# A change to a kernel

A Trainium2 kernel in raw Bass. Each change is traced through the code before it is run; then its result is given, and at the end why.

## The inputs

The reference program's inputs, by name, type and shape:

~~~text
L0_attn_a_x: float32 [2, 1024, 128]
L0_attn_a_Wq_w: float32 [128, 128]
L0_attn_a_Wq_b: float32 [128]
L0_attn_a_Wk_w: float32 [128, 128]
L0_attn_a_Wk_b: float32 [128]
L0_attn_a_Wv_w: float32 [128, 128]
L0_attn_a_Wv_b: float32 [128]
L0_attn_a_Wo_w: float32 [128, 128]
L0_attn_a_Wo_b: float32 [128]
L0_attn_b_norm_weight: float32 [128]
L0_attn_b_w_q: float32 [128, 128]
L0_attn_b_w_k: float32 [128, 128]
L0_attn_b_w_v: float32 [128, 128]
L0_attn_b_w_f: float32 [128, 128]
L0_attn_b_gnorm_weight: float32 [128]
L0_attn_b_w_o: float32 [128, 128]
L0_ffn_Wqkv: float32 [6, 128, 3072]
L0_ffn_q_scale: float32 [6, 64]
L0_ffn_k_scale: float32 [6, 64]
L0_ffn_Wo: float32 [6, 1024, 128]
L0_ffn_ln_g: float32 [6, 128]
L0_ffn_ln_b: float32 [6, 128]
L0_ffn_W1: float32 [6, 128, 682]
L0_ffn_b1: float32 [6, 682]
L0_ffn_W2: float32 [6, 341, 128]
L0_ffn_b2: float32 [6, 128]
~~~

## The kernel

This version passes the check below. Parts that the changes do not touch are left out, as marked.

~~~python
from contextlib import ExitStack
import concourse.bass as bass
from concourse import mybir
F32 = mybir.dt.float32
BF16 = mybir.dt.bfloat16
F32R = mybir.dt.float32r
ALU = mybir.AluOpType
ACT = mybir.ActivationFunctionType
AX = mybir.AxisListType
P = 128
B, T, D = 2, 1024, 128
N = B * T
CH = 512
# ... lines 14 to 17 left out
DEPTH, HEADS, DH, WIN = 6, 16, 64, 32
INNER = HEADS * DH
PAIRS = HEADS // 2
BLK = 64
NB = CH // BLK
KEYS = BLK + WIN
QK_SCALE = 8.0
FI = int(D * 4 * 2 / 3)
FT = -(-FI // P)
# ... lines 27 to 39 left out
SS_SCALE = 2.0 ** 16
SS_EPS = 1e-24 * SS_SCALE
SS_BACK = 8 * 0.6931471805599453
ONE = 1
def pipelined(eng, per, count, lag, slot, peel_last=False):
    def run(it, first=False, end=False):
        for j in range(lag if end else per):
            def unit(k, j=j):
                back, jj = divmod(j - k, per)
                if (first and back < 0) or (end and back >= 0):
                    return None
                return it + back, jj
# ... lines 52 to 59 left out
def hybrid_kernel(nc, w, c, out):
# ... lines 61 to 66 left out
    with ctx:
        ps = ctx.enter_context(nc.psum_tensor("ps", [P, 8 * CH], F32))
        bank = [ps[:, k * CH:(k + 1) * CH] for k in range(8)]
# ... lines 70 to 74 left out
        jmean = sb("jmean", [P, P])
# ... lines 76 to 82 left out
        def cs(k):
            return slice(k * CH, (k + 1) * CH)
# ... lines 85 to 93 left out
        def ln_act(act, n, after=None):
# ... lines 95 to 122 left out
        ln_eps = sb("ln_eps", [P, 1])
        ss_eps = sb("ss_eps", [P, 1])
# ... lines 125 to 151 left out
        S = stack_semaphores(sem)
# ... lines 153 to 183 left out
def stage_a(nc, w, c, sem, bank, wide, xT, y, ident, identb, ln_pe, ln_act, ln_dve, cs, ln_call, cen, sqr, rstd,
# ... lines 185 to 195 left out
    def step_at(x):
        m, i = divmod(x, STEPS)
        c_, j = (0, i) if i < 4 else (1, i - 4)
        q0 = max(P * j, CH * c_)
        return m, c_, j, q0, CH * (c_ + 1)
    def is_diag(x):
        _, c_, j, _, _ = step_at(x)
# ... lines 203 to 232 left out
    with ExitStack() as st:
# ... lines 234 to 237 left out
        bias = sb("a_bias", [P, 4])
# ... lines 239 to 251 left out
        oT = sb("a_oT", [P, T])
# ... lines 253 to 264 left out
        st_mm, exp_done, mask_done, pv_mm, oz_cp = (sem("a_st_mm"), sem("a_exp_done"), sem("a_mask_done"),
# ... lines 266 to 280 left out
        with nc.Block() as block:
# ... lines 282 to 303 left out
            def _(pe):
# ... lines 305 to 333 left out
                def turned_scores(x, e):
                    m, c_, j, q0, q1 = step_at(x)
# ... lines 336 to 344 left out
                def values(x):
                    m, c_, j, q0, q1 = step_at(x)
# ... lines 347 to 417 left out
            def _(act):
# ... lines 419 to 452 left out
                for x in range(LAST):
                    m, c_, j, q0, q1 = step_at(x)
# ... lines 455 to 483 left out
            def _(dve):
# ... lines 485 to 493 left out
                for g in range(GS):
                    for t in turns(g):
# ... lines 496 to 532 left out
                        else:
                            xs = xT[:, n * T:(n + 1) * T]
# ... lines 535 to 543 left out
def stack(rep, ln_call, S, nc, w, c, bank, wide, xT, y, ident, identb, jmean, ln_eps, ss_eps, ss_back,
          ln_pe, ln_act, ln_dve, norm_done, cs, cen, sqr):
    with ExitStack() as st:
        def sb(name, shape, dt=F32):
            return st.enter_context(nc.sbuf_tensor(f"b{rep}_{name}", shape, dt))
        PAD = BLK
        xs = sb("xs", [P, N])
        rot = sb("rot", [P, 4, T])
        band = sb("band", [P, 2, 4 * KEYS], BF16)
        head_of = sb("head_of", [P, 32])
        take = sb("take", [P, 4, P], F32R)
        minus_hi = sb("minus_hi", [P, 1])
        wqkv = sb("wqkv", [P, 3, PAIRS, P])
        wo = sb("wo", [P, PAIRS, P])
        qks = sb("qks", [P, 2, DEPTH])
        lng = sb("lng", [P, 2])
        w1 = sb("w1", [P, 2, FT * P])
        w2 = sb("w2", [P, FT, P])
        b1 = sb("b1", [P, 2, FT])
        b2 = sb("b2", [P, 1])
        sq = sb("sq", [P, 4, CH])
        rn = sb("rn", [P, CH])
        rhi = sb("rhi", [P, CH], F32R)
        rsp = sb("rsp", [P, CH], F32R)
        roll = sb("roll", [P, 12 * CH + PAD + T])
        prc = roll[:, 0:8 * CH].rearrange("p (r i c) -> p r i c", r=4, i=2)
        prs = roll[:, 8 * CH:12 * CH].rearrange("p (r i c) -> p r i c", r=2, i=2)
        kr = roll[:, 12 * CH:12 * CH + PAD + T]
# ... lines 572 to 574 left out
        prob = sb("prob", [P, 4, NB, P])
        nmx = sb("nmx", [P, 2, NB])
        ssm = sb("ssm", [P, 2, NB])
        rinv = sb("rinv", [P, 2, NB])
        pT = sb("pT", [P, 2, 4, P])
        oT = sb("oT", [P, 2, CH])
        hid = sb("hid", [P, FT, CH])
        fin, gel = cen[:, 0, :], cen[:, 1:1 + FT, :]
        fsq, frs = sqr[:, 2, :], sqr[:, 3, :]
        L0 = DEPTH * rep
        FIRST = 2
        PER = 2 * 2 * PAIRS
        HALF = PER // 2
        FLAG = HALF + 3
        FSTEPS = 6
# ... lines 590 to 593 left out
        def um(u):
            return PER * (L0 + u[0]) + u[1], u[1] % 4
        def twos(u):
            return PER // 2 * (L0 + u[0]) + u[1] // 2
# ... lines 598 to 601 left out
        def pair(u):
            return u[1] % HALF // 2
        def chunk(u):
            return 2 * (u[1] // HALF) + u[1] % 2
        def ending(u):
            return isinstance(u[0], int) and u[0] == DEPTH - 1 and u[1] >= HALF
        def ffn(u):
            if u is None or ending(u) or u[1] % HALF >= 2 * FSTEPS:
                return None, None, None
            which, step = divmod(u[1] % HALF, FSTEPS)
            k = 2 * (u[1] // HALF) + which
            return step, k, NC * (L0 + u[0]) + k
        def ffn_out(u):
            if u is None or ending(u) or u[1] % HALF not in (FSTEPS, 2 * FSTEPS):
                return None, None
            k = 2 * (u[1] // HALF) + u[1] % HALF // FSTEPS - 1
            return k, NC * (L0 + u[0]) + k
        UALL, CEND = PER * (L0 + DEPTH), NC * (L0 + DEPTH - 1) + 2
        more = prc[:, :, :, :].rearrange("p a b c -> p (a b) c")
        end_fin, end_fsq, end_frs = (fin, sqr[:, 0, :]), (fsq, sqr[:, 1, :]), (frs, sq[:, 0, :])
        end_gel, end_hid = (gel, sq[:, 1:1 + FT, :]), (hid[:, :, :], more[:, 0:FT, :])
        end_mean, end_var, end_out = (0, 1), (2, 4), (0, 2)
        end_g, end_a = ((5, 6, 0), (1, 5, 6)), ((7, 3, 2), (4, 7, 3))
        def closes(u):
            return pair(u) == PAIRS - 1
        def shifted(k):
            lo = k * CH + (k * CH % T == 0)
            return ((xs[0:BLK, cs(k)], y[0:BLK, cs(k)]),
                    (xs[BLK:P, lo:(k + 1) * CH], y[BLK:P, lo - 1:(k + 1) * CH - 1]))
        with nc.Block() as block:
            @block.sync
            def _(sp):
# ... lines 634 to 636 left out
                def load_wo(li, p, sp=sp):
                    sp.dma_start(wo[:, p, :], w["L0_ffn_Wo"][li, p * P:(p + 1) * P, :]).then_inc(S["wo_ld"], 16)
# ... lines 639 to 641 left out
                for dst, src in ((rot[:, :, :], c["rot"]), (band[:, :, :], c["band"]), (head_of[:, :], c["head_of"]),
                                 (prs[:, 0, 0, :].rearrange("p (s f) -> p s f", s=4), c["take"]),
# ... lines 644 to 648 left out
                sp.wait_ge(S["wqkv_ld"], ONE + 16 * (PAIRS * L0 + FIRST))
# ... lines 650 to 653 left out
                def slot(j, unit, sp=sp):
                    a, b, e = unit(0), unit(1), unit(5)
                    if e and closes(e) and not ending(e):
                        C = NC * (L0 + e[0]) + chunk(e)
                        sp.wait_ge(S["y_add"], ONE + um(e)[0] + 1)
                        sp.wait_ge(S["fin_done"], ONE + 32 * C)
                        for to, frm in shifted(chunk(e)):
                            sp.dma_start(to, frm).then_inc(S["fin_done"], 16)
                    if b:
                        U, r = um(b)
                        if r % 2:
                            g, at = group(b)[0], 4 * (r // 2)
                            sp.wait_ge(S["va_cp"], ONE + U + 1)
                            sp.wait_ge(S["vs_ld"], ONE + 16 * (U - 1))
                            sp.dma_start(vs[0:BLK, g, :, at:at + 4, :], va[BLK:P, g, :, at:at + 4, :]).then_inc(S["vs_ld"], 16)
                            sp.dma_start(vs[BLK:P, g, :, at:at + 4, :], va[0:BLK, g, :, at + 1:at + 5, :]).then_inc(S["vs_ld"], 16)
                        if b[1] > HALF and r == 3 and not (isinstance(b[0], int) and b[0] == DEPTH - 1):
                            sp.wait_ge(S["va_mm"], ONE + U + 1)
                            sp.wait_ge(S["wqkv_ld"], ONE + 16 * (PAIRS * (L0 + b[0] + 1) + pair(b) - 1))
                            load_qkv(b[0] + 1, pair(b) - 1)
                            load_qkv(b[0] + 1, pair(b))
                    if e:
                        U, r = um(e)
                        if e[1] > HALF and e[1] % 2 and not (isinstance(e[0], int) and e[0] == DEPTH - 1):
                            sp.wait_ge(S["wo_mm"], ONE + U + 1)
                            sp.wait_ge(S["wo_ld"], ONE + 16 * (PAIRS * (L0 + e[0] + 1) + pair(e)))
                            load_wo(e[0] + 1, pair(e))
                    if a and HALF <= j < HALF + 3:
# ... lines 682 to 684 left out
                        for i in range(2):
                            ffw.append((w1[:, i, 0:FI], w[f + "W1"][li, :, i * FI:(i + 1) * FI]))
                        for dst, nm in ((lng[:, 0:1], "ln_g"), (lng[:, 1:2], "ln_b"), (b2[:, 0:1], "b2")):
                            ffw.append((dst, w[f + nm][li, :].rearrange("(p a) -> p a", a=1)))
                        for h in range(2):
                            for i in range(FT):
                                n = P if i < FT - 1 else FR
                                ffw.append((b1[0:n, h, i:i + 1], w[f + "b1"][li, h * FI + i * P:h * FI + i * P + n]
                                            .rearrange("(p a) -> p a", a=1)))
                        ffw.append((w2[:, 0:FT - 1, :], w[f + "W2"][li, 0:(FT - 1) * P, :].rearrange("(i p) d -> p i d", p=P)))
                        ffw.append((w2[0:FR, FT - 1, :], w[f + "W2"][li, (FT - 1) * P:FI, :]))
                        if j == HALF and not (isinstance(li, int) and li == 0):
                            sp.wait_ge(S["y_done"], ONE + NC * (L0 + li))
                        for dst, src in ffw[5 * (j - HALF):5 * (j - HALF) + 5]:
                            sp.dma_start(dst, src).then_inc(S["ffw_ld"], 16)
                    if a:
                        U, r = um(a)
                        sp.wait_ge(S["pk_done"], ONE + U + 1)
                        if b:
                            sp.wait_ge(S["add_done"], ONE + um(b)[0] + 1)
# ... lines 705 to 708 left out
                    g = unit(FLAG)
                    ok, OC = ffn_out(g)
                    if ok is not None and not (isinstance(g[0], int) and g[0] == DEPTH - 1):
                        sp.wait_ge(S["y_done"], ONE + OC + 1)
                        sp.wait_ge(S["xin_done"], ONE + 16 * (2 * OC + 8))
                        for to, frm in shifted(ok):
# ... lines 715 to 717 left out
            def _(pool):
# ... lines 719 to 721 left out
                for t in (w1[:, :, :], w2[:, :, :], b1[:, :, :], kr[:, 0:PAD], va[:, :, :, 0, :], prob[:, :, :, 0:P - KEYS]):
                    pool.memset(t, 0.0).then_inc(S["zeroed"], 1)
                pool.wait_ge(S["zeroed"], ONE + ZERO * rep + 6)
                for b in range(B):
                    pool.memset(xs[BLK:P, b * T:b * T + 1], 0.0).then_inc(S["zeroed"], 1)
                def slot(j, unit, pool=pool):
                    v, u = unit(1), unit(3)
                    if v:
                        U, r = um(v)
                        pool.wait_ge(S["swap_ld"], ONE + 64 * (U + 1))
                        pool.tensor_tensor(prc[:, r, :, :], prc[:, r, :, :], sws[:, r % 2, :, :], ALU.add)\
                            .then_inc(S["add_done"], 1)
                    if u:
                        U, r = um(u)
                        pool.wait_ge(S["rinv_done"], ONE + U + 1)
                        pool.tensor_tensor(prob[:, r, :, P - KEYS:P], prob[:, r, :, P - KEYS:P],
                                           rinv[:, r % 2, :].rearrange("p (b a) -> p b a", a=1).broadcast_to([P, NB, KEYS]),
                                           ALU.mult).then_inc(S["pn_done"], 1)
                    step, k, C = ffn(unit(FLAG))
                    if step == 5:
                        pool.wait_ge(S["f_acp"], ONE + FT * C + FT)
                        pool.wait_ge(S["f_gelu"], ONE + C + 1)
                        pool.tensor_tensor(hid[:, :, :], hid[:, :, :], gel, ALU.mult).then_inc(S["f_hid"], 1)
                pipelined(pool, PER, DEPTH, LAG, slot)
            @block.tensor
            def _(pe):
# ... lines 748 to 750 left out
                def key_bank_free(u, pe=pe):
                    step, k, C = ffn(u)
                    if step == 0:
                        pe.wait_ge(S["f_cen"], ONE + C + 1)
                    elif step == 1:
                        pe.wait_ge(S["f_lnv"], ONE + C + 1)
                    elif step in (2, 3, 4):
                        pe.wait_ge(S["f_gcp"], ONE + FT * C + step - 1)
                def hidden_bank_free(u, pe=pe):
                    step, k, C = ffn(u)
                    ok, OC = ffn_out(u)
                    if step in (3, 4, 5):
                        pe.wait_ge(S["f_acp"], ONE + FT * C + step - 2)
                    if ok is not None:
                        pe.wait_ge(S["y_done"], ONE + OC + 1)
                def turn(UD, kd, h, pe=pe):
                    pe.wait_ge(S["pt_cp"], ONE + 2 * UD + h)
                    for i in range(4):
                        e, m = divmod(i, 2)
                        t = pe.transpose(bank[6][:, i * P:(i + 1) * P], prob[:, kd, 4 * e + 2 * h + m, :], ident[:, :])
                    t.then_inc(S["t_mm"], 1)
                def mask(kb, pe=pe):
                    for o, e in ((0, 0), (1, 1), (1, 0), (0, 1)):
                        es = slice(e * DH, (e + 1) * DH)
                        pe.matmul(wide[0][o * BLK:(o + 1) * BLK, e * CH:e * CH + 4 * KEYS], identb[es, es],
                                  band[es, 1 if o or kb % 2 else 0, :], start=True, stop=False, skip_group_check=True)
                def values(d, h, pe=pe):
                    UD, kd = um(d)
# ... lines 779 to 785 stand in the diff
                            n = 2 * (2 * h + m) + o
                            v = va[:, g, pr, 1 + 4 * c2 + n // 2, :] if o else vs[:, g, pr, 4 * c2 + n // 2, :]
                            for e in range(2):
                                es = slice(e * DH, (e + 1) * DH)
                                t = pe.matmul(bank[7][es, n * BLK:(n + 1) * BLK], v[:, es],
                                              pT[:, h, 2 * e + m, o * BLK:(o + 1) * BLK],
                                              start=(n == 0), stop=(n == NB - 1), skip_group_check=True)
                    t.then_inc(S["pv_mm"], 1)
                def strips(U, b, pe=pe):
                    pe.wait_ge(S["sqk_done"], ONE + U + 1)
                    pe.wait_ge(S["sqq_done"], ONE + U + 1)
# ... lines 797 to 803 stand in the diff
                    a, p, b, d, e, f, f0 = unit(0), unit(1), unit(2), unit(4), unit(5), unit(FLAG), unit(FLAG + 1)
                    step, fk, C = ffn(f)
                    ok, OC = ffn_out(f)
                    if d:
# ... lines 808 to 813 stand in the diff
                            pe.wait_ge(S["wo_ld"], ONE + 16 * PAIRS * (L0 + 1))
# ... lines 815 to 821 stand in the diff
                        W = wqkv[:, :, pair(a), :]
                        X = xs[:, cs(k)]
                        if isinstance(a[0], int) and a[0] == 0:
                            pe.wait_ge(S["wqkv_ld"], ONE + 16 * (PAIRS * L0 + (FIRST if j < 2 * FIRST else PAIRS)))
                        elif j < HALF and r == 0:
                            pe.wait_ge(S["wqkv_ld"], ONE + 16 * (PAIRS * (L0 + a[0]) + pair(a) + 2))
                        if j % HALF < 2:
                            pe.wait_ge(S["xin_done"], ONE + 16 * (8 * (L0 + a[0]) + 2 * (k + 1)))
# ... lines 830 to 860 stand in the diff
                        pe.sem_inc(S["s_go"], 1)
                        mask(kb)
                        for m in range(4):
                            for o, e2 in ((0, 0), (1, 1), (1, 0), (0, 1)):
                                n = 2 * m + o
                                at = PAD + (kb % 2) * CH + n * BLK - WIN
                                es = slice(e2 * DH, (e2 + 1) * DH)
                                g = pe.matmul(wide[0][o * BLK:(o + 1) * BLK, e2 * CH + m * KEYS:e2 * CH + (m + 1) * KEYS],
# ... lines 869 to 898 stand in the diff
                        p0 = pair(a) - r // 2
                        for t in range(2):
                            at = (2 * (j // HALF) + r // 2) * CH + (2 * (r % 2) + t) * P
                            m = pe.matmul(bank[0][:, 2 * t * P:2 * (t + 1) * P], xs[:, at:at + P], wqkv[:, 2, p0:p0 + 2, :].rearrange("p a f -> p (a f)"),
                                          start=(t == 0), stop=(t == 1), skip_group_check=True)
                        m.then_inc(S["va_mm"], 1)
                pipelined(pe, PER, DEPTH, LAG, slot)
                pe.wait_ge(S["va_cp"], ONE + UALL)
                pe.wait_ge(S["qn_done"], ONE + UALL)
                pe.wait_ge(S["kn_done"], ONE + UALL)
                for n in range(2):
                    if n == 1:
                        pe.wait_ge(S["pk_done"], ONE + UALL)
                        pe.wait_ge(S["f_gcp"], ONE + FT * CEND)
                    pe.wait_ge(S["fin_done"], ONE + 32 * (CEND + n + 1))
                    pe.matmul(bank[end_mean[n]], jmean[:, :], xs[:, cs(2 + n)], start=True, stop=True).then_inc(S["f_mean"], 1)
                pe.wait_ge(S["exp_done"], ONE + UALL)
                pe.wait_ge(S["f_gcp"], ONE + FT * CEND)
                for n in range(2):
                    pe.wait_ge(S["f_sq"], ONE + CEND + n + 1)
                    pe.matmul(bank[end_var[n]], jmean[:, :], end_fsq[n], start=True, stop=True).then_inc(S["f_var"], 1)
# ... lines 920 to 922 left out
                pe.wait_ge(S["y_add"], ONE + UALL)
                for n in range(2):
                    pe.wait_ge(S["f_in"], ONE + CEND + n + 1)
                    for i in range(FT):
                        if n == 0 and i == 2:
                            pe.wait_ge(S["f_cen"], ONE + CEND + 1)
                            pe.wait_ge(S["f_lnv"], ONE + CEND + 1)
                        elif n == 1 and i == 0:
                            pe.wait_ge(S["f_cen"], ONE + CEND + 2)
                            pe.wait_ge(S["f_lnv"], ONE + CEND + 2)
                        elif n == 1:
                            pe.wait_ge(S["f_gcp"], ONE + FT * CEND + i)
                            pe.wait_ge(S["f_acp"], ONE + FT * CEND + i)
                        pe.matmul(bank[end_g[n][i]], w1[:, 1, i * P:(i + 1) * P], end_fin[n], start=True, stop=True)\
                            .then_inc(S["f_g"], 1)
                        pe.matmul(bank[end_a[n][i]], w1[:, 0, i * P:(i + 1) * P], end_fin[n], start=True, stop=True)\
                            .then_inc(S["f_a"], 1)
                pe.wait_ge(S["f_gcp"], ONE + FT * CEND + FT)
                pe.wait_ge(S["f_acp"], ONE + FT * CEND + FT)
                for n in range(2):
                    pe.wait_ge(S["f_hid"], ONE + CEND + n + 1)
                    for i in range(FT):
                        m = pe.matmul(bank[end_out[n]], w2[:, i, :], end_hid[n][:, i, :], start=(i == 0), stop=(i == FT - 1))
                    m.then_inc(S["f_out"], 1)
            @block.scalar
            def _(act):
                ln_act(act, ln_call)
                act.preload_act_table_set("natural_log_exp_and_others")
                def slot(j, unit, act=act):
                    a, p, c_, d, e, f, f0 = unit(0), unit(1), unit(3), unit(4), unit(5), unit(FLAG), unit(FLAG + 1)
                    step, fk, C = ffn(f)
                    before, fk0, C0 = ffn(f0)
                    def turned(h):
                        act.wait_ge(S["t_mm"], ONE + 2 * UD + h + 1)
                        act.activation(pT[:, h, :, :], bank[6].rearrange("p (i q) -> p i q", i=4), ACT.Copy)\
                            .then_inc(S["pt_cp"], 1)
# ... lines 959 to 981 stand in the diff
                        at = 1 + 4 * (rp // 2) + 2 * (rp % 2)
# ... lines 983 to 988 stand in the diff
                    if before == 5:
                        act.preload_act_table_set("natural_log_exp_and_others")
                    if c_:
                        UC, kc = um(c_)
                        act.wait_ge(S["smax_done"], ONE + UC + 1)
                        for i in range(NB):
                            h, m = divmod(i, 4)
# ... lines 996 to 1022 stand in the diff
                def last_shift(n, act=act):
                    act.wait_ge(S["y_add"], ONE + UALL - 1 + n)
                    act.wait_ge(S["va_mm"], ONE + UALL)
                    for to, frm in shifted(2 + n):
                        act.activation(to, frm, ACT.Copy).then_inc(S["fin_done"], 16)
                def last_square(n, act=act):
                    act.wait_ge(S["f_cen"], ONE + CEND + n + 1)
                    act.activation(end_fsq[n], end_fin[n], ACT.Square).then_inc(S["f_sq"], 1)
                def last_rstd(n, act=act):
                    act.wait_ge(S["f_var"], ONE + CEND + n + 1)
                    act.activation(end_frs[n], bank[end_var[n]], ACT.Ln, bias=ln_eps[:, 0:1]).then_inc(S["f_lnv"], 1)
                    act.wait_ge(S["f_lnv"], ONE + CEND + n + 1)
                    act.activation(end_frs[n], end_frs[n], ACT.Exp, scale=-0.5).then_inc(S["f_rstd"], 1)
                def last_in(n, act=act):
                    act.wait_ge(S["f_norm"], ONE + CEND + n + 1)
                    act.activation(end_fin[n], end_fin[n], ACT.Identity, bias=lng[:, 1:2]).then_inc(S["f_in"], 1)
                def last_gate(n, act=act):
                    for i in range(FT):
                        act.wait_ge(S["f_g"], ONE + FT * (CEND + n) + i + 1)
                        act.activation(end_gel[n][:, i, :], bank[end_g[n][i]], ACT.Identity, bias=b1[:, 1, i:i + 1])\
                            .then_inc(S["f_gcp"], 1)
                def last_gelu(n, act=act):
                    act.wait_ge(S["f_gcp"], ONE + FT * (CEND + n) + FT)
# ... lines 1046 to 1061 left out
            def _(dve):
                def shift(k, dve=dve):
                    if k == 0:
                        dve.wait_ge(S["zeroed"], ONE + ZERO * (rep + 1))
                    for to, frm in shifted(k):
                        dve.tensor_copy(to, frm).then_inc(S["xin_done"], 16)
                ln_dve(dve, ln_call, lambda k: xT[:, cs(k)], lambda k: y[:, cs(k)], each=shift)
                dve.wait_ge(S["const_ld"], ONE + 80 * (rep + 1))
                dve.tensor_copy(take[:, :, :], prs[:, 0, 0, :].rearrange("p (s f) -> p s f", s=4)).then_inc(S["take_set"], 1)
                dve.wait_ge(norm_done, NC * (ln_call + 1))
                dve.wait_ge(S["take_set"], ONE + rep + 1)
                dve.wait_ge(S["ld"], ONE + 64 * (rep + 1))
                def products(U, r, a, i, done, dve=dve):
                    t = slice((r % 2) * CH, (r % 2 + 1) * CH)
                    scale = qks[:, i, a[0]:a[0] + 1] if isinstance(a[0], int) else qks[:, i, bass.ds(a[0], 1)]
                    both = bank[i][:, :].rearrange("p (a c) -> p a c", a=1).broadcast_to([P, 2, CH])
# ... lines 1078 to 1106 stand in the diff
                            .rearrange("p h (i k) -> p h i k", k=KEYS)
                        dve.wait_ge(S["s_mm"], ONE + UC + 1)
# ... lines 1109 to 1143 stand in the diff
                        dve.wait_ge(S["y_done"], ONE + CEND - 1 + k)
                    else:
                        dve.wait_ge(S["y_add"], ONE + UALL - 3 + k)
                    dve.tensor_tensor(xT[:, cs(k)], xT[:, cs(k)], y[:, cs(k)], ALU.add).then_inc(S["x_done"], 1)
                def last_cen(n, dve=dve):
                    dve.wait_ge(S["f_mean"], ONE + CEND + n + 1)
                    dve.tensor_tensor(end_fin[n], xs[:, cs(2 + n)], bank[end_mean[n]], ALU.subtract).then_inc(S["f_cen"], 1)
                def last_norm(n, dve=dve):
                    dve.wait_ge(S["f_rstd"], ONE + CEND + n + 1)
                    dve.scalar_tensor_tensor(out=end_fin[n], in0=end_fin[n], scalar=lng[:, 0:1], in1=end_frs[n],
                                             op0=ALU.mult, op1=ALU.mult).then_inc(S["f_norm"], 1)
                def last_hidden(n, i, dve=dve):
                    dve.wait_ge(S["f_a"], ONE + FT * (CEND + n) + i + 1)
                    dve.tensor_scalar(end_hid[n][:, i, :], bank[end_a[n][i]], b1[:, 0, i:i + 1], None, ALU.add).then_inc(S["f_acp"], 1)
                def last_product(n, dve=dve):
                    dve.wait_ge(S["f_acp"], ONE + FT * (CEND + n) + FT)
                    dve.wait_ge(S["f_gelu"], ONE + CEND + n + 1)
                    dve.tensor_tensor(end_hid[n], end_hid[n], end_gel[n], ALU.mult).then_inc(S["f_hid"], 1)
                def last_out(n, dve=dve):
# ... lines 1163 to 1165 left out
                    dve.scalar_tensor_tensor(out=x, in0=bank[end_out[n]], scalar=b2[:, 0:1], in1=x, op0=ALU.add, op1=ALU.add)\
# ... lines 1167 to 1173 left out
                for i in range(FT):
# ... lines 1175 to 1184 left out
def stage_c(nc, w, c, sem, ps, bank, xT, y, ident, jmean, ln_eps, cen, sqr, rstd, ln_pe, ln_act, ln_dve, norm_done, cs, ln_call):
    with ExitStack() as st:
        def sb(name, shape, dt=F32):
            return st.enter_context(nc.sbuf_tensor("c_" + name, shape, dt))
# ... lines 1189 to 1204 left out
        oT = sb("oT", [P, N])
# ... lines 1206 to 1240 left out
        def rms_act(act, n, src):
            act.preload_act_table_set("natural_log_exp_and_others")
            for k in range(NC):
                act.activation(sqr[:, k, :], src(k), ACT.Square).then_inc(rsq_done, 1)
            for k in range(NC):
                act.wait_ge(rms_mm, NC * n + k + 1)
                act.activation(rstd[:, k, :], bank[4 + k], ACT.Ln, bias=ln_eps[:, 0:1]).then_inc(rln_done, 1)
            for k in range(NC):
                act.wait_ge(rln_done, NC * n + k + 1)
                act.activation(rstd[:, k, :], rstd[:, k, :], ACT.Exp, scale=-0.5).then_inc(rrs_done, 1)
        def rms_pe(pe, n):
            for k in range(NC):
                pe.wait_ge(rsq_done, NC * n + k + 1)
                pe.matmul(bank[4 + k], jmean[:, :], sqr[:, k, :], start=True, stop=True).then_inc(rms_mm, 1)
        def rms_dve(dve, n, t):
            for k in range(NC):
                dve.wait_ge(rrs_done, NC * n + k + 1)
                dve.scalar_tensor_tensor(out=t(k), in0=t(k), scalar=gains[:, n:n + 1], in1=rstd[:, k, :],
                                         op0=ALU.mult, op1=ALU.mult).then_inc(rms_done, 1)
# ... lines 1260 to 1265 left out
        with nc.Block() as block:
# ... lines 1267 to 1277 left out
            def _(pe):
# ... lines 1279 to 1286 left out
                for k in range(NC):
                    pe.wait_ge(rms_done, k + 1)
                    for i in range(5):
# ... lines 1290 to 1297 left out
                        elif i < 4:
# ... lines 1299 to 1317 left out
            def _(act):
# ... lines 1319 to 1339 left out
                for k in range(NC):
                    act.wait_ge(f_act, k + 1)
                    act.activation(e[:, cs(k)], e[:, cs(k)], ACT.Exp, scale=-1.0).then_inc(f_act, 1)
                for k in range(NC):
                    act.wait_ge(f_act, NC + k + 1)
                    act.activation(e[:, cs(k)], e[:, cs(k)], ACT.Ln, bias=1.0).then_inc(f_act, 1)
                for k in range(NC):
                    act.wait_ge(f_dve, k + 1)
                    act.activation(lam[:, cs(k)], f[:, cs(k)], ACT.Exp, scale=1.0 / GATE).then_inc(f_act, 1)
# ... lines 1349 to 1351 left out
                for k in range(NC):
                    act.activation(e[:, cs(k)], f[:, cs(k)], ACT.Tanh, scale=-0.5 / GATE).then_inc(f_act, 1)
# ... lines 1354 to 1357 left out
            def _(dve):
# ... lines 1359 to 1364 left out
                for k in range(NC):
                    dve.wait_ge(f_act, 2 * NC + k + 1)
                    dve.scalar_tensor_tensor(out=f[:, cs(k)], in0=f[:, cs(k)], scalar=0.0, in1=e[:, cs(k)], op0=ALU.min,
                                             op1=ALU.subtract).then_inc(f_dve, 1)
                for k in range(NC):
                    dve.wait_ge(f_act, 4 * NC + k + 1)
                    hi = fh[:, 4 * k:4 * k + 4, :].rearrange("p n d -> p (n d)")
                    dve.scalar_tensor_tensor(out=fl[:, 4 * k:4 * k + 4, :].rearrange("p n d -> p (n d)"), in0=f[:, cs(k)],
                                             scalar=1.0 / GATE, in1=hi.bitcast(F32), op0=ALU.mult,
                                             op1=ALU.subtract).then_inc(f_dve, 1)
                for k in range(NC):
                    dve.wait_ge(f_act, 5 * NC + k + 1)
                    dve.scalar_tensor_tensor(out=sf[:, cs(k)], in0=lam[:, cs(k)], scalar=1.0, in1=e[:, cs(k)], op0=ALU.add,
                                             op1=ALU.mult).then_inc(f_dve, 1)
# ... lines 1379 to 1396 left out
        def chunk(u, t, i):
            g = (TU * u + t) * 2 + i
            return g // CB, g % CB
# ... lines 1400 to 1817 left out
def constants():
# ... lines 1819 to 1832 left out
    scale = base[None, :].astype(np.float64) ** power[:, None]
    scale = np.concatenate([scale, scale], -1)
# ... lines 1835 to 1849 left out
    at, half = np.arange(P) % CK, np.arange(P) // CK
# ... lines 1851 to 1882 left out
~~~

## The check

Each version is built for the chip and then run in the instruction-level simulator with its race detector on. The run must end, and the outputs must be finite and agree with the reference within bounds. A version can fail by a data race, a semaphore race, a deadlock, NaN or inf, wrong values, a read of memory that it has not written, or a refusal by the build. The simulator fills memory that was never written with NaN and refuses most reads of bytes that still belong to an earlier tile.

## Change 1, to the kernel above

~~~diff
--- before.py
+++ after.py
@@ -779,7 +779,6 @@
                     g, pr, c2 = group(d)
                     pe.wait_ge(S["pt_cp"], ONE + 2 * UD + h + 1)
                     if h == 0:
-                        pe.wait_ge(S["y_add"], ONE + UD)
                         pe.wait_ge(S["vs_ld"], ONE + 64 * fours(d) + 32 * (kd % 2 + 1))
                     for m in range(2):
                         for o in range(2):
@@ -797,7 +796,7 @@
                     if b:
                         pe.wait_ge(S["qn_done"], ONE + um(b)[0] + 1)
                     for s in range(4):
-                        m = pe.matmul(bank[2][32 * s:32 * s + 32, :], head_of[:, :], sq[:, s, :],
+                        m = pe.matmul(bank[7][32 * s:32 * s + 32, :], head_of[:, :], sq[:, s, :],
                                       start=True, stop=True, skip_group_check=True)
                     m.then_inc(S["ss_mm"], 1)
                 def slot(j, unit, pe=pe):
@@ -808,6 +807,7 @@
                         UD, kd = um(d)
                         pe.wait_ge(S["pn_done"], ONE + UD + 1)
                         turn(UD, kd, 0)
+                    key_bank_free(f0)
                     if e:
                         UE, ke = um(e)
                         if isinstance(e[0], int) and e[0] == 0:
@@ -815,7 +815,14 @@
                         elif e[1] < HALF and e[1] % 2 == 0:
                             pe.wait_ge(S["wo_ld"], ONE + 16 * (PAIRS * (L0 + e[0]) + pair(e) + 1))
                         pe.wait_ge(S["o_cp"], ONE + UE + 1)
-                        pe.matmul(bank[7], wo[:, pair(e), :], oT[:, ke % 2, :], start=True, stop=True).then_inc(S["wo_mm"], 1)
+                        pe.wait_ge(S["y_add"], ONE + UE)
+                        pe.matmul(bank[3][:, :], wo[:, pair(e), :], oT[:, ke % 2, :], start=True, stop=True).then_inc(S["wo_mm"], 1)
+                    hidden_bank_free(f0)
+                    if b:
+                        UB, kb = um(b)
+                        pe.wait_ge(S["split_done"], ONE + twos(b) + 1)
+                        pe.matmul(bank[2][:, :], take[:, 2 * (kb % 2) + 1, :], rsp[:, :], start=True, stop=True)
+                        pe.matmul(bank[7], take[:, 2 * (kb % 2), :], rsp[:, :], start=True, stop=True).then_inc(S["nb_mm"], 1)
                     if a:
                         U, r = um(a)
                         k = chunk(a)
@@ -830,31 +837,36 @@
                         if p:
                             pe.wait_ge(S["pk_done"], ONE + um(p)[0] + 1)
                         pe.matmul(bank[1][:, :], W[:, 1, :], X, start=True, stop=True).then_inc(S["k_mm"], 1)
-                    if b:
-                        UB, kb = um(b)
-                        pe.wait_ge(S["split_done"], ONE + twos(b) + 1)
-                        key_bank_free(f0)
-                        if j % 2 == 0 and p:
-                            pe.wait_ge(S["ln_done"], ONE + twos(p) + 1)
-                        pe.matmul(bank[2][:, :], take[:, 2 * (kb % 2), :], rsp[:, :], start=True, stop=True)
-                        if e:
-                            pe.wait_ge(S["y_add"], ONE + UE + 1)
-                        pe.matmul(bank[7], take[:, 2 * (kb % 2) + 1, :], rsp[:, :], start=True, stop=True)\
-                            .then_inc(S["nb_mm"], 1)
-                    if a:
                         pe.wait_ge(S["va_cp"], ONE + U)
                         pe.matmul(bank[0][:, :], W[:, 0, :], X, start=True, stop=True).then_inc(S["q_mm"], 1)
                     if d:
                         turn(UD, kd, 1)
-                    hidden_bank_free(f0)
+                    if b and (step in (3, 4, 5) or ok is not None):
+                        pe.wait_ge(S["kn_done"], ONE + UB + 1)
                     if step in (3, 4, 5):
                         i = step - 3
-                        pe.matmul(bank[3][:, :], w1[:, 0, i * P:(i + 1) * P], fin, start=True, stop=True).then_inc(S["f_a"], 1)
+                        pe.matmul(bank[2][:, :], w1[:, 0, i * P:(i + 1) * P], fin, start=True, stop=True).then_inc(S["f_a"], 1)
                     if ok is not None:
                         pe.wait_ge(S["f_hid"], ONE + OC + 1)
                         for i in range(FT):
-                            m = pe.matmul(bank[3][:, :], w2[:, i, :], hid[:, i, :], start=(i == 0), stop=(i == FT - 1))
+                            m = pe.matmul(bank[2][:, :], w2[:, i, :], hid[:, i, :], start=(i == 0), stop=(i == FT - 1))
                         m.then_inc(S["f_out"], 1)
+                    if a and j % 2:
+                        strips(U, b)
+                    if e and step in (0, 1, 2, 3, 4):
+                        pe.wait_ge(S["y_add"], ONE + UE + 1)
+                    if step == 0:
+                        pe.wait_ge(S["fin_done"], ONE + 32 * (C + 1))
+                        pe.matmul(bank[3][:, :], jmean[:, :], xs[:, cs(fk)], start=True, stop=True).then_inc(S["f_mean"], 1)
+                    elif step == 1:
+                        pe.wait_ge(S["f_sq"], ONE + C + 1)
+                        pe.matmul(bank[3][:, :], jmean[:, :], fsq, start=True, stop=True).then_inc(S["f_var"], 1)
+                    elif step in (2, 3, 4):
+                        i = step - 2
+                        pe.wait_ge(S["f_in"], ONE + C + 1)
+                        if fk == 0:
+                            pe.wait_ge(S["ffw_ld"], ONE + 208 * (L0 + f[0] + 1))
+                        pe.matmul(bank[3][:, :], w1[:, 1, i * P:(i + 1) * P], fin, start=True, stop=True).then_inc(S["f_g"], 1)
                     if b:
                         pe.wait_ge(S["exp_done"], ONE + UB)
                         pe.wait_ge(S["kn_done"], ONE + UB + 1)
@@ -869,30 +881,13 @@
                                               prc[es, kb, 0, n * BLK:(n + 1) * BLK], kr[es, at:at + KEYS],
                                               start=False, stop=(m == 3), skip_group_check=True)
                         g.then_inc(S["s_mm"], 1)
-                    if a and j % 2:
-                        strips(U, b)
                     if d:
-                        if b:
-                            pe.wait_ge(S["kn_done"], ONE + UB + 1)
+                        if a and j % 2:
+                            pe.wait_ge(S["ln_done"], ONE + twos(a) + 1)
+                        elif b:
+                            pe.wait_ge(S["qn_done"], ONE + UB + 1)
                         values(d, 0)
                         values(d, 1)
-                    if step in (0, 1, 2, 3, 4):
-                        if b:
-                            pe.wait_ge(S["qn_done"], ONE + UB + 1)
-                        if a and j % 2:
-                            pe.wait_ge(S["ln_done"], ONE + twos(a) + 1)
-                    if step == 0:
-                        pe.wait_ge(S["fin_done"], ONE + 32 * (C + 1))
-                        pe.matmul(bank[2][:, :], jmean[:, :], xs[:, cs(fk)], start=True, stop=True).then_inc(S["f_mean"], 1)
-                    elif step == 1:
-                        pe.wait_ge(S["f_sq"], ONE + C + 1)
-                        pe.matmul(bank[2][:, :], jmean[:, :], fsq, start=True, stop=True).then_inc(S["f_var"], 1)
-                    elif step in (2, 3, 4):
-                        i = step - 2
-                        pe.wait_ge(S["f_in"], ONE + C + 1)
-                        if fk == 0:
-                            pe.wait_ge(S["ffw_ld"], ONE + 208 * (L0 + f[0] + 1))
-                        pe.matmul(bank[2][:, :], w1[:, 1, i * P:(i + 1) * P], fin, start=True, stop=True).then_inc(S["f_g"], 1)
                     if a:
                         pe.wait_ge(S["sqq_done"], ONE + U + 1)
                         pe.wait_ge(S["pq_done"], ONE + U + 1)
@@ -959,23 +954,26 @@
                     def inverse_norms(n):
                         act.wait_ge(S["ss_mm"], ONE + n + 1)
                         act.wait_ge(S["split_done"], ONE + n)
-                        act.activation(rn[:, :], bank[2][:, :], ACT.Ln, bias=ss_eps[:, 0:1], scale=SS_SCALE)\
+                        act.activation(rn[:, :], bank[7], ACT.Ln, bias=ss_eps[:, 0:1], scale=SS_SCALE)\
                             .then_inc(S["ln_done"], 1)
                         act.wait_ge(S["ln_done"], ONE + n + 1)
                         act.activation(rhi[:, :], rn[:, :], ACT.Exp, bias=ss_back[:, 0:1], scale=-0.5).then_inc(S["hi_done"], 1)
                         act.wait_ge(S["hi_done"], ONE + n + 1)
                         act.activation(rn[:, :], rn[:, :], ACT.Exp, bias=ss_back[:, 0:1], scale=-0.5).then_inc(S["rn_done"], 1)
+                    if before == 1:
+                        act.wait_ge(S["f_var"], ONE + C0 + 1)
+                        act.activation(frs, bank[3][:, :], ACT.Ln, bias=ln_eps[:, 0:1]).then_inc(S["f_lnv"], 1)
+                    elif before in (2, 3, 4):
+                        i = before - 2
+                        act.wait_ge(S["f_g"], ONE + FT * C0 + i + 1)
+                        act.activation(gel[:, i, :], bank[3][:, :], ACT.Identity, bias=b1[:, 1, i:i + 1]).then_inc(S["f_gcp"], 1)
+                    if before == 1:
+                        act.wait_ge(S["f_lnv"], ONE + C0 + 1)
+                        act.activation(frs, frs, ACT.Exp, scale=-0.5).then_inc(S["f_rstd"], 1)
                     if e:
                         UE, ke = um(e)
                         act.wait_ge(S["pv_mm"], ONE + 2 * UE + 2)
                         act.activation(oT[:, ke % 2, :], bank[7], ACT.Copy).then_inc(S["o_cp"], 1)
-                    if before == 1:
-                        act.wait_ge(S["f_var"], ONE + C0 + 1)
-                        act.activation(frs, bank[2][:, :], ACT.Ln, bias=ln_eps[:, 0:1]).then_inc(S["f_lnv"], 1)
-                    elif before in (2, 3, 4):
-                        i = before - 2
-                        act.wait_ge(S["f_g"], ONE + FT * C0 + i + 1)
-                        act.activation(gel[:, i, :], bank[2][:, :], ACT.Identity, bias=b1[:, 1, i:i + 1]).then_inc(S["f_gcp"], 1)
                     if p:
                         UP, rp = um(p)
                         act.wait_ge(S["va_mm"], ONE + UP + 1)
@@ -983,6 +981,9 @@
                         act.activation(va[:, group(p)[0], :, at:at + 2, :].rearrange("p e t d -> p t e d"),
                                        bank[0][:, :].rearrange("p (t e d) -> p t e d", t=2, e=2), ACT.Copy)\
                             .then_inc(S["va_cp"], 1)
+                    if step == 1:
+                        act.wait_ge(S["f_cen"], ONE + C + 1)
+                        act.activation(fsq, fin, ACT.Square).then_inc(S["f_sq"], 1)
                     if d:
                         UD, kd = um(d)
                         turned(0)
@@ -996,27 +997,21 @@
                             g = act.activation(prob[:, kc, i, P - KEYS:P], wide[0][:, h * CH + m * KEYS:h * CH + (m + 1) * KEYS],
                                                ACT.Exp, bias=nmx[:, kc % 2, i:i + 1])
                         g.then_inc(S["exp_done"], 1)
-                    if before == 1:
-                        act.wait_ge(S["f_lnv"], ONE + C0 + 1)
-                        act.activation(frs, frs, ACT.Exp, scale=-0.5).then_inc(S["f_rstd"], 1)
-                    if step == 1:
-                        act.wait_ge(S["f_cen"], ONE + C + 1)
-                        act.activation(fsq, fin, ACT.Square).then_inc(S["f_sq"], 1)
                     if a:
                         U, r = um(a)
                         act.wait_ge(S["k_mm"], ONE + U + 1)
                         act.activation(sq[:, 2 * (r % 2) + 1, :], bank[1][:, :], ACT.Square).then_inc(S["sqk_done"], 1)
                         act.wait_ge(S["q_mm"], ONE + U + 1)
                         act.activation(sq[:, 2 * (r % 2), :], bank[0][:, :], ACT.Square).then_inc(S["sqq_done"], 1)
-                    if step == 2:
-                        act.wait_ge(S["f_norm"], ONE + C + 1)
-                        act.activation(fin, fin, ACT.Identity, bias=lng[:, 1:2]).then_inc(S["f_in"], 1)
                     if d:
                         turned(1)
                     if step == 5:
                         act.preload_act_table_set("gelu_and_others")
                         act.wait_ge(S["f_gcp"], ONE + FT * C + FT)
                         act.activation(gel, gel, ACT.Gelu).then_inc(S["f_gelu"], 1)
+                    if step == 2:
+                        act.wait_ge(S["f_norm"], ONE + C + 1)
+                        act.activation(fin, fin, ACT.Identity, bias=lng[:, 1:2]).then_inc(S["f_in"], 1)
                     if a and j % 2:
                         inverse_norms(twos(a))
                 pipelined(act, PER, DEPTH, LAG, slot)
@@ -1078,29 +1073,26 @@
                     dve.scalar_tensor_tensor(out=two_runs((2 * r + i) * CH, (8 + 2 * (r % 2) + i) * CH), in0=both, scalar=scale,
                                              in1=rot[:, 2 * i:2 * i + 2, t], op0=ALU.mult, op1=ALU.mult).then_inc(S[done], 1)
                 def slot(j, unit, dve=dve):
-                    p, b, c_, d, e, f, f0 = unit(1), unit(2), unit(3), unit(4), unit(5), unit(FLAG), unit(FLAG + 1)
+                    p, b, c_, e, f, f0 = unit(1), unit(2), unit(3), unit(5), unit(FLAG), unit(FLAG + 1)
                     step, fk, C = ffn(f)
                     before, fk0, C0 = ffn(f0)
                     ok, OC = ffn_out(f0)
-                    if d:
-                        UD, kd = um(d)
-                        dve.wait_ge(S["exp_done"], ONE + UD + 1)
-                        dve.tensor_reduce(ssm[:, kd % 2, :], prob[:, kd, :, P - KEYS:P], AX.X, ALU.add)\
-                            .then_inc(S["ssum_done"], 1)
-                        dve.wait_ge(S["ssum_done"], ONE + UD + 1)
-                        dve.reciprocal(rinv[:, kd % 2, :], ssm[:, kd % 2, :]).then_inc(S["rinv_done"], 1)
-                    if before in (3, 4, 5):
-                        i = before - 3
-                        dve.wait_ge(S["f_a"], ONE + FT * C0 + i + 1)
-                        dve.tensor_scalar(hid[:, i, :], bank[3][:, :], b1[:, 0, i:i + 1], None, ALU.add).then_inc(S["f_acp"], 1)
                     if p:
                         UP, rp = um(p)
                         if c_:
                             dve.wait_ge(S["swap_ld"], ONE + 64 * (UP - 1))
                         dve.wait_ge(S["sqq_done"], ONE + UP + 1)
                         products(UP, rp, p, 0, "pq_done")
+                    if before in (3, 4, 5):
+                        i = before - 3
+                        dve.wait_ge(S["f_a"], ONE + FT * C0 + i + 1)
+                        dve.tensor_scalar(hid[:, i, :], bank[2][:, :], b1[:, 0, i:i + 1], None, ALU.add).then_inc(S["f_acp"], 1)
+                    if p:
                         dve.wait_ge(S["sqk_done"], ONE + UP + 1)
                         products(UP, rp, p, 1, "pk_done")
+                    if before == 0:
+                        dve.wait_ge(S["f_mean"], ONE + C0 + 1)
+                        dve.tensor_tensor(fin, xs[:, cs(fk0)], bank[3][:, :], ALU.subtract).then_inc(S["f_cen"], 1)
                     if c_:
                         UC, kc = um(c_)
                         sc = wide[0][:, :].rearrange("p (h c) -> p h c", h=2)[:, :, 0:4 * KEYS]\
@@ -1109,35 +1101,38 @@
                         dve.tensor_reduce(nmx[:, kc % 2, :], sc, AX.X, ALU.max, negate=True).then_inc(S["smax_done"], 1)
                     if ok is not None:
                         dve.wait_ge(S["f_out"], ONE + OC + 1)
-                        dve.scalar_tensor_tensor(out=y[:, cs(ok)], in0=bank[3][:, :], scalar=b2[:, 0:1], in1=y[:, cs(ok)],
+                        dve.scalar_tensor_tensor(out=y[:, cs(ok)], in0=bank[2][:, :], scalar=b2[:, 0:1], in1=y[:, cs(ok)],
                                                  op0=ALU.add, op1=ALU.add).then_inc(S["y_done"], 1)
-                    if before == 0:
-                        dve.wait_ge(S["f_mean"], ONE + C0 + 1)
-                        dve.tensor_tensor(fin, xs[:, cs(fk0)], bank[2][:, :], ALU.subtract).then_inc(S["f_cen"], 1)
                     if b and j % 2 == 0:
                         n = twos(b)
                         dve.wait_ge(S["rn_done"], ONE + n + 1)
                         dve.scalar_tensor_tensor(out=rsp[:, :], in0=rhi[:, :].bitcast(F32), scalar=minus_hi[:, 0:1], in1=rn[:, :],
                                                  op0=ALU.mult, op1=ALU.add).then_inc(S["split_done"], 1)
-                    if e:
-                        UE, ke = um(e)
-                        ys = y[:, cs(chunk(e))]
-                        dve.wait_ge(S["wo_mm"], ONE + UE + 1)
-                        dve.tensor_tensor(ys, bank[7], ys, ALU.add).then_inc(S["y_add"], 1)
-                    if b:
-                        UB, kb = um(b)
-                        dve.wait_ge(S["add_done"], ONE + UB + 1)
-                        dve.wait_ge(S["nb_mm"], ONE + UB + 1)
-                        dve.tensor_tensor(prc[:, kb, 0, :], prc[:, kb, 0, :], bank[2][:, :], ALU.mult).then_inc(S["qn_done"], 1)
-                    if b:
-                        at = PAD + (kb % 2) * CH
-                        dve.tensor_tensor(kr[:, at:at + CH], prc[:, kb, 1, :], bank[7], ALU.mult).then_inc(S["kn_done"], 1)
                     if step == 2:
                         dve.wait_ge(S["f_rstd"], ONE + C + 1)
                         if fk == 0:
                             dve.wait_ge(S["ffw_ld"], ONE + 208 * (L0 + f[0] + 1))
                         dve.scalar_tensor_tensor(out=fin, in0=fin, scalar=lng[:, 0:1], in1=frs,
                                                  op0=ALU.mult, op1=ALU.mult).then_inc(S["f_norm"], 1)
+                    if e:
+                        UE, ke = um(e)
+                        ys = y[:, cs(chunk(e))]
+                        dve.wait_ge(S["wo_mm"], ONE + UE + 1)
+                        dve.tensor_tensor(ys, bank[3][:, :], ys, ALU.add).then_inc(S["y_add"], 1)
+                    if b:
+                        UB, kb = um(b)
+                        dve.wait_ge(S["add_done"], ONE + UB + 1)
+                        dve.wait_ge(S["nb_mm"], ONE + UB + 1)
+                        dve.tensor_tensor(prc[:, kb, 0, :], prc[:, kb, 0, :], bank[7], ALU.mult).then_inc(S["qn_done"], 1)
+                    if b:
+                        at = PAD + (kb % 2) * CH
+                        dve.tensor_tensor(kr[:, at:at + CH], prc[:, kb, 1, :], bank[2][:, :], ALU.mult).then_inc(S["kn_done"], 1)
+                    if c_:
+                        dve.wait_ge(S["exp_done"], ONE + UC + 1)
+                        dve.tensor_reduce(ssm[:, kc % 2, :], prob[:, kc, :, P - KEYS:P], AX.X, ALU.add)\
+                            .then_inc(S["ssum_done"], 1)
+                        dve.wait_ge(S["ssum_done"], ONE + UC + 1)
+                        dve.reciprocal(rinv[:, kc % 2, :], ssm[:, kc % 2, :]).then_inc(S["rinv_done"], 1)
                 pipelined(dve, PER, DEPTH, LAG, slot)
                 def add_x(k, dve=dve):
                     if k < 2:
~~~

### Trace

1. Hunks in order.
   - PE `values`: drops `y_add >= ONE+UD`.
   - `strips`: sums of squares go to bank 7, not 2.
   - PE slot: `key_bank_free(f0)` comes first. Then `wo` goes into bank 3 behind `y_add >= ONE+UE`, then `hidden_bank_free(f0)`, then the two `take` products: index 2(kb%2)+1 to bank 2, index 2(kb%2) to bank 7.
   - `f_a` and `f_out` move to bank 2 behind `kn_done`. `strips` moves forward. `f_mean`, `f_var`, `f_g` move to bank 3 behind `y_add`, ahead of the scores. `values` waits on `ln_done` or `qn_done`.
   - ACT: Ln reads bank 7, FFN reads use bank 3, and the `f_sq`, `f_rstd`, `f_in` work moves.
   - DVE: the sum and reciprocal go from d to c_, at the slot's end. `hid` and `y_done` read bank 2, `f_cen` and `y_add` read bank 3, `qn` reads bank 7, `kn` reads bank 2.

2. Slot t has p=t-1, b=t-2, c_=t-3, d=t-4, e=t-5, f=t-19, f0=t-20 (FLAG = 16+3). Are q and k norms swapped? `strips` is unchanged in `sq[:, s, :]`, with q at 2(r%2) and k at 2(r%2)+1. Bank 7 gets the even `take` index and multiplies `prc[:, kb, 0, :]`, which is q. Bank 2 gets the odd index and feeds `kr`. Both sides changed together.

3. Bank 3. Slot 5: `wo` for e=0 waits `y_add >= ONE`, satisfied initially for rep 0, and increments `wo_mm`; DVE reads bank 3 and increments `y_add`. Slot 6 waits `ONE+1`. At slot 19 (step 0), `wo` for e=14 is followed by `y_add >= ONE+15` and then `f_mean`. At slot 20, does `wo` overwrite the mean? `key_bank_free(f0)` waits `f_cen >= ONE+C+1`, issued after DVE reads it. At slot 21 it is `f_lnv`, and at 22 to 24 `f_gcp` at 3C+1 to 3C+3. Each bank 3 reader is waited for before the next `wo`, so no collision there.

4. Bank 2. Slot 2 writes the k norm; `kn_done` is awaited before the scores, so slot 3 may write again. At slot 22 (step 3), `kn_done >= ONE+UB+1` precedes `f_a`. At slot 23, `hidden_bank_free(f0)` waits `f_acp >= ONE+3C+1` before the next `take` product. For f=6, `f_out` is at slot 25, and slot 26 waits `y_done`. For f=12, slot 31 then 32 does the same, with b still present in the drain. Closed.

5. Bank 7 has three tenants. Slot 1: strips, then Ln. Slot 2: `take` product waits `split_done` for pair 0, and that split follows `rn_done`, hence `ln_done`. Slot 3, with e absent: does nb for b=1 overwrite q norms of b=0 under DVE? Slot 2 scores waited `kn_done` for b=0, issued after `qn`. The Trainium skill calls the VectorE queue strict FIFO; here that concerns reading PSUM, and the kn increment comes with the later op. For odd t the product is followed by strips, which waits `qn_done` of b; then `values` waits `ln_done >= ONE+twos(a)+1`. Even t waits `qn_done`. The next slot waits `o_cp >= ONE+UE+1` before nb. In drain slots 34 and 35 (a and b absent), the e block's `o_cp` wait precedes `values`. Closed.

6. Does the removed `y_add` wait leave a hole? It kept `values` off bank 7 while the output product was read there. That product now lives in bank 3, with its own `y_add` waits.

7. Cycle hunt at an odd slot with step 2, t=21. PE needs `o_cp` (ACT, after `pv_mm` of slot 20) and `split_done` (DVE slot 20). K waits `pk_done` (DVE slot 21, from squares of slot 20). Strips waits `sqq_done` of slot 21. ACT gets there after exp, which needs `smax_done`, which needs `s_mm` of slot 20. PE then waits `y_add` of slot 21. DVE passes `f_rstd` first, and ACT issues that at the top of slot 21 from `f_var` of slot 20. PE then waits `f_in`; ACT issues it after `turned(1)`, whose transpose PE already issued, and before `inverse_norms`. Nothing loops back.

8. Step 0 at slot 19: `fin_done` now precedes the scores. SP needs `y_add` of e=14, given by DVE slot 19 with no dependence on slot 19 scores. SP's preceding slot waits on `pk_done` for unit 18, which is early in DVE slot 19, and then on `add_done` of unit 17, from Pool slot 18. Step 1 at slot 20: `f_sq` needs ACT after `f_cen`; DVE issues `f_cen` before smax, and PE has issued `f_mean` at slot 19. Both pass.

9. `f_out` at slot 25 waits `f_hid`. Pool slot 24 waits `f_acp` 3C+3, produced in DVE slot 25 from `f_a` of slot 24, and `f_gelu` from ACT slot 24. DVE's `qn` in slot 25 needs pool `add_done` of unit 23, issued at pool slot 24 before its block. Thus `kn_done` followed by `f_hid` does not close a circle.

10. Moved reciprocal: does `rinv[:, kc % 2, :]` overwrite values Pool still reads? The write for c+2 comes after `s_mm` of c+2. PE issued those scores after `turn` of d=c, which waited `pn_done` for c. Ordered. `nmx` alternates, and DVE now waits for exp of c before continuing. DVE slot t waits `exp_done` of t-3; ACT reaches it from smax of the same DVE slot, issued earlier. The consumer at Pool u=t-3 agrees.

11. FFN data: `f_rstd` follows its own `f_lnv` wait, and `f_norm` follows `f_rstd`. `fin` is read by `f_a` until step 5, and the next `f_cen` needs a later `f_mean`; matmuls complete in program order per the skill's TensorE page. Table sets: Gelu steps fall at slots 24 and 30, even, so `inverse_norms` does not follow in them. Slots 25 and 31 reload before exp, and no Ln or Exp is ahead of that (before is 5).

12. `y` overlap: at slot 26 `y_done` touches chunk 0 and `y_add` for e=21 touches chunk 3. At slot 32 they are chunks 1 and 3. Disjoint. `sq` is rewritten only after the `ss_mm` wait inside `inverse_norms`.

13. Tail: `end_mean` uses banks 0 and 1, `end_var` banks 2 and 4. Bank 2's last reader is `kn`, awaited at UALL. Banks 7 and 3 for `end_a` come behind `y_add >= ONE+UALL`, and `o_cp` was awaited by the last `wo`. `end_a[0]` reaches bank 2 after `f_lnv`. Lines 920 to 922 are omitted and concern nothing that the verdict rests on.

14. No fault stands. The riskiest new access is `values` in bank 7 directly after strips and Ln; `pe.wait_ge(S["ln_done"], ONE + twos(a) + 1)` closes it, and `o_cp` closes the far side. The forecast is that the version passes.

Verdict before the run: it passes the check (chance of passing: 88 in 100).

### Result

The version passed the check. It also gave the right result on a Trainium2 chip.

## Why change 1 passed

A near version failed with a data race:

~~~text
PsumBankConflict: PSUM bank conflict (core 0): PE WRITE(ps) and the earlier DVE READ(ps) both use PSUM bank 3, partitions 0-31, and nothing orders them: the earlier instruction is DVE instruction #2091 and engine PE is only synchronized with DVE instructions through #2090.
Prior Instruction I-15876 : DVE TensorTensor wait:S[b_wo_mm]>=192 out=[dt.float32@y_set+1024:[[2048, 128], [1, 512]]] in=[dt.float32@ps_set+1536:[[4096, 128], [1, 512]], dt.float32@y_set+1024:[[2048, 128], [1, 512]]] op=AluOpType.add  update:S[b_y_add]++1
[cut]
~~~

From that version to this one:

~~~diff
--- before.py
+++ after.py
@@ -816,4 +816,5 @@
                             pe.wait_ge(S["wo_ld"], ONE + 16 * (PAIRS * (L0 + e[0]) + pair(e) + 1))
                         pe.wait_ge(S["o_cp"], ONE + UE + 1)
+                        pe.wait_ge(S["y_add"], ONE + UE)
                         pe.matmul(bank[3][:, :], wo[:, pair(e), :], oT[:, ke % 2, :], start=True, stop=True).then_inc(S["wo_mm"], 1)
                     hidden_bank_free(f0)
~~~

The output product now lives in bank 3, and DVE reads it there for `y_add`. The tightest place is the last unit. `pe.wait_ge(S["y_add"], ONE + UE)` holds the next product back until that read is done.

While d exists, another chain gives the same order: `turn` waits `pn_done`, which needs `rinv_done`. DVE now issues that reciprocal at the end of the previous slot, after that slot's `y_add`. For unit 191 there is no d and no b. `o_cp` comes from ACT and says nothing of DVE's read.

The near version lacks only the `y_add` wait. Its message names the DVE read of bank 3 that waits `b_wo_mm>=192`. That is ONE + 190 + 1, so unit 190, and the output at `y_set+1024` is its chunk 2. The message names only the bank and the DVE side of the pair, so the PE write is likely the product of unit 191. PE being synchronized only through DVE #2090 fits the reciprocal of unit 191 as the last ordered instruction (likely).

The deciding rule is the message's: a PE write and a DVE read of one PSUM bank on the same partitions must be ordered. The Trainium skill's PSUM page states the same per bank and 32-partition quadrant. With the wait, the value 192 must arrive before unit 191 is written.

The trace in hindsight. The forecast was right. Step 3 decided it: it put `y_add >= ONE+UE` before the product and required each bank 3 reader to be waited for. It ran slots 5, 6 and 19 to 24 and never the last product, the only one for which this wait stands alone. Step 6 relied on the same waits. Step 14 ranked bank 7 as the riskiest place, while the near run failed in bank 3. Step 13 rested on a guess that the omitted lines 920 to 922 decide nothing. The simulator pass settles the doubts about cycles in steps 7 to 9 for the simulated run, and the separate chip run gave the right result.

To carry over. When a pipelined kernel moves a product to another PSUM bank, list the waits that order the previous reader before the next write, and repeat the list for the last drain slot, where the waits tied to younger units are gone.
